# A change to a kernel

A Trainium2 kernel in raw Bass. Each change is traced through the code before it is run; then its result is given, and at the end why.

## The inputs

From the reference program:

~~~python
kernel_name = 'mk_lm_tower_d2_tok_ids1024_r4_cfcb1d'
~~~

The reference program's inputs, by name, type and shape:

~~~text
x: int32 [1, 2048]
L0_tok_emb_table: float32 [8000, 128]
L0_tok_W_word: float32 [128, 256]
L0_tok_b_word: float32 [256]
L0_tok_W_pos: float32 [128, 256]
L0_tok_b_pos: float32 [256]
L0_tok_gamma: float32 [256]
L0_tok_beta: float32 [256]
L0_attn_ln1_g: float32 [256]
L0_attn_ln1_b: float32 [256]
L0_attn_ln2_g: float32 [256]
L0_attn_ln2_b: float32 [256]
L0_attn_tm_mu_k: float32 [256]
L0_attn_tm_mu_v: float32 [256]
L0_attn_tm_mu_r: float32 [256]
L0_attn_time_decay: float32 [256]
L0_attn_time_first: float32 [256]
L0_attn_Wk: float32 [256, 256]
L0_attn_Wv: float32 [256, 256]
L0_attn_Wr: float32 [256, 256]
L0_attn_Wo: float32 [256, 256]
L0_attn_router_w: float32 [256, 8]
L0_attn_cm_mu_k: float32 [8, 256]
L0_attn_cm_mu_r: float32 [8, 256]
L0_attn_eWk: float32 [8, 256, 512]
L0_attn_eWv: float32 [8, 512, 256]
L0_attn_eWr: float32 [8, 256, 256]
L0_ffn_w_gate: float32 [704, 256]
L0_ffn_w_up: float32 [704, 256]
L0_ffn_w_down: float32 [256, 704]
L1_attn_Wq: float32 [256, 256]
L1_attn_Wk: float32 [256, 256]
L1_attn_Wv: float32 [256, 256]
L1_attn_Wo: float32 [256, 256]
L1_attn_Wg: float32 [256, 256]
L1_attn_bg: float32 [256]
L1_ffn_norm_scale: float32 [256]
L1_ffn_w_router: float32 [8, 256]
L1_ffn_w_up: float32 [8, 1024, 256]
L1_ffn_w_down: float32 [8, 256, 512]
~~~

## The kernel

This version passes the check below. Parts that the changes do not touch are left out, as marked.

~~~python
from contextlib import ExitStack
import numpy as np
import concourse.bass as bass
from concourse import mybir
ALU = mybir.AluOpType
ACT = mybir.ActivationFunctionType
AX_X = mybir.AxisListType.X
F32 = mybir.dt.float32
I32 = mybir.dt.int32
P = 128
S = 2048
D = 256
KT = D // P
NT = S // P
# ... lines 15 to 32 left out
Q_IDENT, Q_BEFORE, Q_SHIFT, Q_LAST, Q_CAUSAL, Q_ONES = range(6)
K_EVEN, K_ODD, K_MHALF = 0, 1, 2
K_REV = 3
K_TILE0 = K_REV + E
K_BLOCK = K_TILE0 + NS
K_LANE = K_BLOCK + HV // 2
K_TOKEN = K_LANE + P
NK = K_TOKEN + NT
class Tile:
    def __init__(self, turn, half, past=0, quarter=None):
        while half < 0:
            turn, half = turn - 1, half + 2
        while half > 1:
            turn, half = turn + 1, half - 2
        self.turn, self.half, self.past = turn, half, past
        self.i = turn * 2 + half
        self.peeled = isinstance(turn, int)
        self.quarter = quarter if quarter is not None else self.i % 4 if self.peeled else None
    def back(self, n):
        return Tile(self.turn, self.half - n, self.past, None if self.quarter is None else (self.quarter - n) % 4)
    def unshared(self):
        return Tile(self.turn, self.half)
    def older(self, n):
        return self.i >= n if self.peeled else True
def done(eng, sem, t, per=1):
    eng.wait_ge(sem, t.i * per + (t.past * per + per))
def freed(eng, sem, t, ago=2, per=1):
    if t.older(ago):
        eng.wait_ge(sem, t.i * per + (t.past - ago + 1) * per)
def landed(eng, sems, t, dmas=1):
    eng.wait_ge(sems[t.half], t.turn * (16 * dmas) + (t.past // 2 + 1) * 16 * dmas)
class Line:
    def __init__(self, eng, sem):
        self.eng, self.sem, self.n = eng, sem, 0
    def mark(self, ins):
        self.n += 1
        ins.then_inc(self.sem, 1)
    def link(self, ins):
        self.mark(ins)
        self.eng.wait_ge(self.sem, self.n)
class Chain:
    def __init__(self, eng, sem, per):
        self.eng, self.sem, self.per = eng, sem, per
    def start(self, t):
        self.base = t.i * self.per if self.per > 1 else t.i
        self.n = t.past * self.per
        self.last = self.n + self.per
    def mark(self, ins):
        self.n += 1
        ins.then_inc(self.sem, 1)
    def link(self, ins):
        self.mark(ins)
        self.eng.wait_ge(self.sem, self.base + self.n)
    def end(self):
        assert self.n == self.last, (self.n, self.last)
def walk(eng, tiles, stages, past=0, body=2):
    most = max(lag for lag, _ in stages)
    first = -(-(most + body) // body) * body
    for s in range(first):
        for lag, step in stages:
            if 0 <= s - lag < tiles:
                step(Tile(s // 2, s % 2, past).back(lag))
    with eng.Fori(first // body, tiles // body) as turn:
        for k in range(body):
            for lag, step in stages:
                step(Tile(turn * (body // 2), k, past, k % 4 if body == 4 else None).back(lag))
    for s in range(tiles, tiles + most):
        for lag, step in stages:
            if 0 <= s - lag < tiles:
                step(Tile(s // 2, s % 2, past).back(lag))
def tower(nc, a, out):
    ctx = ExitStack()
    with ctx:
        def sb(name, shape, dt=F32):
            return ctx.enter_context(nc.sbuf_tensor(name, shape, dt))
        def sem(name):
            return ctx.enter_context(nc.semaphore(name))
        def sem2(name):
            return [sem(f"{name}_{n}") for n in range(2)]
        bank = [ctx.enter_context(nc.psum_tensor(f"bank{n}", [P, 512], F32)) for n in range(8)]
        rows0 = nc.dram_tensor("rows0", [S, 2 * D], F32).ap()
        rows1 = nc.dram_tensor("rows1", [S, D], F32).ap()
# ... lines 115 to 124 left out
        ident, before = consts[:, Q_IDENT, :], consts[:, Q_BEFORE, :]
# ... lines 126 to 137 left out
        mean, rstd, var = stat[:, 0, :], stat[:, 1, :], stat[:, 2, :]
# ... lines 139 to 176 left out
        s_const = sem("consts_in")
        s_w = {n: sem(f"w_{n}_in") for n in ("tok", "att0", "exp0", "exp1")}
        s_fin = {n: sem(f"phase_{n}") for n in "ABCDEFGH"}
        def barrier(eng, name):
            eng.drain().then_inc(s_fin[name], 1)
            eng.wait_ge(s_fin[name], 5)
# ... lines 183 to 188 left out
        sA_idx, sA_emb, sA_pe = sem("A_index"), sem2("A_table_rows"), sem2("A_position_rows")
        sA_lk, sA_T, sA_Te = sem("A_leaky"), sem("A_transposed"), sem("A_transposed_out")
        sA_mm, sA_h, sA_st = sem("A_product"), sem("A_raw_h"), sem("A_stats")
        s_line = sem("vector_line")
        s_vecprep, s_zero, s_decay = sem("vector_constants"), sem("pool_set"), sem("decay_exp")
        sN_var, sN_pow = sem("norm_var"), sem("norm_pow")
# ... lines 195 to 198 left out
        B_mix = early(2, 3, KT, CH)
        B_kvr = cut(2, 3, KT, CH)
        B_s = cut(3 * KT, 1 + CH)
        B_d = shaped(w_gate0[:, 0:4 * KT * CH], 4, KT, CH)
        B_e = shaped(w_gate0[:, 4 * KT * CH:8 * KT * CH], 4, KT, CH)
        B_n = cut(2, KT, CH)
        B_y = early(2, KT, CH)
        sB_xn, sB_T, sB_x, sB_t = sem("B_xn"), sem("B_transposed"), sem("B_x"), sem("B_part")
        sB_mix, sB_mm, sB_kvr = sem("B_mixed"), sem("B_products"), sem("B_kvr")
        sB_d, sB_e, sB_y = sem("B_exponents"), sem("B_exps"), sem("B_y")
        sB_o, sB_r, sB_hu = sem("B_out_product"), sem("B_residual"), sem2("h_plus_u")
        sB_c1, sB_c2 = sem("B_steps_1"), sem("B_steps_2")
        sB_now, sB_inv = sem("B_present_part"), sem("B_inverse")
        fresh()
        C_n = cut(4, D)
        C_rows = cut(2, 2, D)
        C_T = cut(2, 2 * P)
        logits = cut(NT, E)
        rt = cut(8, NT, E)
        ramp = cut(2, NT + 8, E)
        pick = cut(8, NT)
        cmp_exp = cut(NS, E)
        texp_f = cut(NS)
        at_float = cut(2, 2 * NT)
        hot_tile = cut(2, NT, NS)
        hot_place = shaped(spare, 2, NT, P)
        C = [{k: sem(f"C_{k}") for k in ("rows", "T", "Te", "logit", "log_out", "shift", "before", "diff",
                                            "steps", "mask", "count", "slots", "tokens",
                                            "route_exp", "route_in")}
             | {"stored": sem2("C_stored")}] * 2
        fresh()
        X_g = cut(2, 2 * D)
        X_T = cut(2, 4, P)
        X_mix = cut(2, 4, P)
        X_r = cut(2, F)
        X_hT = cut(2, FK * P)
        X_sg = cut(2, F)
        X_y = cut(2, D)
        Z_g = shaped(spare, 2, 2, ZB, D)
        fresh()
        Z_o = cut(2, ZB, D)
        X = [{k: sem(f"X_{k}") for k in ("idx", "T", "Te", "mix", "mm1", "relu", "hT", "hTe", "mm2", "gate", "y")}
             | {"rows": sem2("X_rows"), "stored": sem2("X_stored")}] * 2
        Z = [{k: sem(f"Z_{k}") for k in ("idx", "add", "steps")}
             | {"rows": sem2("Z_rows"), "out": sem2("Z_out")}] * 2
        fresh()
        NG = 2 * FI // P
        DC = -(-FI // P)
        DL = FI - (DC - 1) * P
        HF = FI // 2
        QW = -(-(NG * D + KT * FI) // (NT * 16)) * 16
        early = part_of(w_val, 0)
        E_w = early(NT * QW)
        E_wgu, E_wd = E_w[:, 0:NG * D], E_w[:, NG * D:NG * D + KT * FI]
        E_wt, E_wq = early(QW), early(QW)
        E_wm = early(3, QW // 16)
        E_guT = shaped(w_ffn[:, 0:KT * 2 * FI], KT, 2 * FI)
        E_dT = shaped(w_ffn[:, KT * 2 * FI:], DC, D)
        E_x = cut(2, D)
# ... lines 258 to 268 left out
        sE_w, sE_we, sE_win = sem("E_weight_transposed"), sem("E_weight_out"), sem("E_weights_in")
        sE_qs, sE_hs = sem("E_rows_rounded"), sem("E_hidden_rounded")
        sE_wq, sE_cw = sem("E_weights_quantised"), sem("E_weight_steps")
        sE_q, sE_T, sE_Te, sE_gu = sem("E_quantised"), sem("E_transposed"), sem("E_transposed_out"), sem("E_gate_up")
        sE_sl, sE_h, sE_hT, sE_hTe = sem("E_silu"), sem("E_hidden"), sem("E_hidden_T"), sem("E_hidden_T_out")
        sE_dn, sE_add, sE_prod = sem("E_down"), sem("E_added"), sem("E_product_read")
        sE_c1, sE_c2, sE_c3 = sem("E_steps_1"), sem("E_steps_2"), sem("E_steps_3")
# ... lines 276 to 296 left out
        F_dn = cut(2, NH)
        sF = {k: sem(f"F_{k}") for k in ("win", "x", "T", "Te", "proj", "evac", "gz", "evac_v", "qf", "exp", "sp", "sT",
                                         "sTe", "sc", "pm", "num", "state", "stadd", "o", "oT",
                                         "oTe", "wo", "add", "c_sp", "c_o", "c_st", "c_y", "c_add", "c_g")}
        block = ctx.enter_context(nc.Block())
        V, G, M, A = nc.vector, nc.gpsimd, nc.tensor, nc.scalar
        @block.sync
        def _(sp):
            sp.dma_start(consts[:, :, :], a["squares"]).then_inc(s_const, 16)
            sp.dma_start(small[:, :], a["small"]).then_inc(s_const, 16)
            sp.dma_start(cols[:, :], a["cols"]).then_inc(s_const, 16)
            sp.dma_start(rows[:, :, :], a["rows"].partition_broadcast(P)).then_inc(s_const, 16)
            sp.dma_start(tokens[:, :], a["x"]).then_inc(s_const, 16)
            sp.dma_start(A_w[:, :, :], a["w_tok"]).then_inc(s_w["tok"], 16)
            sp.dma_start(A_b[0:2, :], a["b_tok"]).then_inc(s_w["tok"], 16)
            sp.dma_start(E_wgu, a["w_gu"]).then_inc(sE_win, 16)
            sp.dma_start(E_wd, a["w_dn"]).then_inc(sE_win, 16)
            sp.dma_start(w_att0[:, :, :, :], a["w_att0"]).then_inc(s_w["att0"], 16)
            sp.dma_start(w_rt[:, :, :, :], a["w_rt"]).then_inc(s_w["att0"], 16)
            def positions(t):
                freed(sp, sA_lk, t)
                sp.dma_start(A_in[:, t.half, P:2 * P], a["pe"][bass.ds(t.i * P, P), :]).then_inc(sA_pe[t.half], 16)
            walk(sp, NT, [(0, positions)])
            sp.dma_start(w_key, a["w_key"]).then_inc(s_w["exp0"], 16)
            barrier(sp, "A")
            barrier(sp, "B")
            sp.dma_start(w_val, a["w_val"]).then_inc(s_w["exp0"], 16)
# ... lines 324 to 330 stand in the diff
                    sp.dma_start(dram[bass.ds(t.i * P, P), :], src).then_inc(C[n]["stored"][t.half], 16)
                return step
            def rows_stored(n):
                for half in range(2):
                    sp.wait_ge(C[n]["stored"][half], 16 * NT // 2 * (n + 1))
            def store_results(n):
                def step(t):
                    done(sp, X[n]["y"], t)
                    sp.dma_start(result[n][bass.ds(t.i * P, P), :], X_y[:, t.half, :])\
                      .then_inc(X[n]["stored"][t.half], 16)
                walk(sp, NS, [(0, step)], n * NS)
                for half in range(2):
                    sp.wait_ge(X[n]["stored"][half], 16 * NS // 2 * (n + 1))
            walk(sp, NT, [(0, store_rows(0, rows0, 2 * D))])
            rows_stored(0)
            barrier(sp, "C")
            store_results(0)
            barrier(sp, "D")
            sp.wait_ge(Z[0]["add"], NT // ZB)
            sp.dma_start(w_up1, a["w_up1"]).then_inc(s_w["exp1"], 16)
            sp.dma_start(w_down1, a["w_down1"]).then_inc(s_w["exp1"], 16)
# ... lines 352 to 358 stand in the diff
            barrier(sp, "H")
            def store_out(b):
                done(sp, Z[1]["add"], b)
                sp.dma_start(out[bass.ds(b.i * (ZB * P), ZB * P), :].rearrange("(j p) d -> p j d", p=P),
                             Z_o[:, b.half, :, :]).then_inc(Z[1]["out"][b.half], 16)
            walk(sp, NT // ZB, [(0, store_out)], NT // ZB)
            for half in range(2):
                sp.wait_ge(Z[1]["out"][half], 16 * NT // ZB // 2)
        @block.gpsimd
        def _(pool):
            pool.wait_ge(s_const, 16 * 5)
            def gather_table(t):
                freed(pool, sA_lk, t)
                G.tensor_copy(idx_now[:, t.half, 0:1], tokens[:, bass.ds(t.i, 1)]).then_inc(sA_idx, 1)
                pool.drain()
                pool.indirect_dma_start(out=A_in[:, t.half, 0:P], out_offset=None, in_=a["emb"],
                                        in_offset=bass.IndirectOffsetOnAxis(ap=idx_now[:, t.half, 0:1], axis=0))\
                    .then_inc(sA_emb[t.half], 16)
            walk(pool, NT, [(0, gather_table)])
            def powers(n):
                pool.wait_ge(sN_var, n + 1)
                G.tensor_tensor(rstd, var, small[:, K_MHALF:K_MHALF + 1].broadcast_to([P, NT]), ALU.pow)\
                    .then_inc(sN_pow, 1)
            powers(0)
            powers(1)
            powers(2)
            barrier(pool, "A")
# ... lines 386 to 393 left out
            walk(pool, NC, [(2, mix_first), (2, mix_y)])
            def add_u(n):
                G.tensor_tensor(h[:, :, :], h[:, :, :], u[:, :, :], ALU.add).then_inc(sB_hu[n], 1)
            def gather_rows(n, dram, width):
                def step(t):
                    freed(pool, X[n]["T"], t)
                    G.tensor_copy(idx_now[:, t.half, 0:1], slot_tok[:, bass.ds(t.i, 1)]).then_inc(X[n]["idx"], 1)
                    pool.drain()
                    pool.indirect_dma_start(out=X_g[:, t.half, 0:width], out_offset=None, in_=dram,
                                            in_offset=bass.IndirectOffsetOnAxis(ap=idx_now[:, t.half, 0:1], axis=0))\
                        .then_inc(X[n]["rows"][t.half], 16)
                walk(pool, NS, [(0, step)], n * NS)
            def gather_results(n):
                def step(b):
                    freed(pool, Z[n]["add"], b)
                    G.tensor_copy(idx_back[:, b.half, :, :], slot[:, :, bass.ds(b.i * ZB, ZB)]).then_inc(Z[n]["idx"], 1)
                    pool.drain()
                    for j in range(ZB):
                        for k in range(2):
                            pool.indirect_dma_start(out=Z_g[:, b.half, k, j, :], out_offset=None, in_=result[n],
                                                    in_offset=bass.IndirectOffsetOnAxis(
                                                        ap=idx_back[:, b.half, k, j:j + 1], axis=0))\
                                .then_inc(Z[n]["rows"][b.half], 16)
                walk(pool, NT // ZB, [(0, step)], n * NT // ZB)
# ... lines 418 to 436 left out
            walk(pool, NT, [(0, scale_q), (1, scale_h)])
# ... lines 438 to 446 left out
            gather_rows(1, rows1, D)
# ... lines 448 to 450 left out
        def _(pe):
# ... lines 452 to 457 left out
            def tok_T(t):
                done(pe, sA_lk, t)
                freed(pe, sA_Te, t)
                for k in range(2):
                    ins = pe.transpose(bank[t.half][:, k * P:k * P + P], A_lk[:, t.half, k * P:k * P + P], ident)
# ... lines 463 to 469 left out
            walk(pe, NT, [(1, tok_mm), (0, tok_T)])
            pe.wait_ge(sE_wq, NT)
            pe.wait_ge(sA_Te, NT)
            for n in range(NG):
                if n >= 2:
                    pe.wait_ge(sE_we, n - 1)
                for k in range(KT):
                    ins = pe.transpose(bank[n % 2][:, k * P:k * P + P], E_wgu[:, n * D + k * P:n * D + k * P + P],
                                       ident)
                ins.then_inc(sE_w, 1)
            for c in range(DC):
# ... lines 481 to 483 left out
                for m in range(KT):
                    ins = pe.transpose(bank[n % 2][0:w, m * P:m * P + P], E_wd[:, m * FI + c * P:m * FI + c * P + w],
                                       ident)
# ... lines 487 to 489 left out
            def mix_T(c):
                done(pe, sB_xn, c)
                freed(pe, sB_x, c)
                for k in range(KT):
                    for j in range(TPC):
                        ins = pe.transpose(bank[c.half][:, k * CH + j * P:k * CH + j * P + P],
                                           B_xn[:, c.half, j, k * P:k * P + P], ident)
                ins.then_inc(sB_T, 1)
            def mix_mm(c):
                done(pe, sB_mix, c)
                freed(pe, sB_kvr, c, 1)
                for s in range(3):
                    for m in range(KT):
                        ins = product(bank[2 + s][:, m * CH:m * CH + CH],
                                      [(w_att0[:, s, k, m * P:m * P + P], B_mix[:, c.half, s, k, :])
                                       for k in range(KT)])
                ins.then_inc(sB_mm, 1)
            def mix_out(c):
                done(pe, sB_y, c)
                freed(pe, sB_r, c, 1)
                for j in range(TPC):
                    ins = product(bank[5 + j][:, 0:D],
                                  [(B_y[:, c.half, k, j * P:j * P + P], w_att0[:, 3, k, :]) for k in range(KT)])
                ins.then_inc(sB_o, 1)
            walk(pe, NC, [(3, mix_out), (1, mix_mm), (0, mix_T)])
            barrier(pe, "B")
            def rows_T(n):
                def step(t):
                    done(pe, C[n]["rows"], t)
# ... lines 519 to 525 stand in the diff
                        pairs = [(shift, C_n[:, t.quarter, :])]
                        if t.older(1):
                            pairs.append((last, C_n[:, t.back(1).quarter, :]))
                        product(bank[4 + t.half][:, 0:D], pairs).then_inc(C[0]["shift"], 1)
                return step
            def rows_logit(n):
                def step(t):
                    done(pe, C[n]["Te"], t)
                    freed(pe, C[n]["log_out"], t)
                    product(bank[2 + t.half][:, 0:E],
                            [(C_T[:, t.half, k * P:k * P + P], w_rt[:, n, k, :]) for k in range(KT)])\
                        .then_inc(C[n]["logit"], 1)
                return step
            def counts(n):
                pe.wait_ge(C[n]["mask"], n + 1)
                mask = rt[:, 4, :, :].rearrange("p t e -> p (t e)")
                pe.matmul(bank[6][:, 0:P], before, mask, start=True, stop=True)
                pe.matmul(bank[7][:, 0:P], ones, mask, start=True, stop=True).then_inc(C[n]["count"], 1)
            def slot_tokens(n):
                for k in range(2):
                    pe.wait_ge(C[n]["slots"], 2 * n + k + 1)
                    for t in range(NT):
                        ins = pe.matmul(bank[5][:, 0:NS], hot_place[:, k, t, :], hot_tile[:, k, t, :],
                                        start=k == 0 and t == 0, stop=k == 1 and t == NT - 1)
                ins.then_inc(C[n]["tokens"], 1)
            walk(pe, NT, [(1, rows_logit(0)), (0, rows_T(0))], body=4)
            counts(0)
# ... lines 553 to 555 left out
            def exp_T(n, cols_):
                def step(t):
                    landed(pe, X[n]["rows"], t)
                    freed(pe, X[n]["Te"], t)
                    for k in range(cols_):
                        ins = pe.transpose(bank[t.half][:, k * P:k * P + P], X_g[:, t.half, k * P:k * P + P], ident)
                    ins.then_inc(X[n]["T"], 1)
                return step
            def expert(eng, t):
                return eng.value_load(tile_exp[0:1, bass.ds(t.i, 1)], min_val=0, max_val=E - 1)
            def exp0_first(t):
# ... lines 567 to 570 left out
                product(bank[2 + t.half][:, 0:F],
                        [(X_mix[:, t.half, k, :], w_key[:, bass.ds(e * (KT * F) + k * F, F)]) for k in range(KT)])
                product(bank[6 + t.half][:, 0:D],
                        [(X_mix[:, t.half, 2 + k, :], w_gate0[:, bass.ds(e * (KT * D) + k * D, D)])
                         for k in range(KT)]).then_inc(X[0]["mm1"], 1)
            def exp_hT(n, ready, banks):
                def step(t):
# ... lines 578 to 580 left out
                    for k in range(FK):
                        ins = pe.transpose(b[:, k * P:k * P + P], X_r[:, t.half, k * P:k * P + P], ident)
                    ins.then_inc(X[n]["hT"], 1)
                return step
            def exp0_second(t):
                e = expert(pe, t)
                done(pe, X[0]["hTe"], t)
                product(bank[6 + t.half][:, D:2 * D],
                        [(X_hT[:, t.half, k * P:k * P + P], w_val[:, bass.ds(e * (FK * D) + k * D, D)])
                         for k in range(FK)]).then_inc(X[0]["mm2"], 1)
            walk(pe, NS, [(0, exp_T(0, 4)), (2, exp_hT(0, X[0]["relu"], [bank[4], bank[5]])),
                          (1, exp0_first), (2, exp0_second)])
            barrier(pe, "D")
            def ffn_T(t):
                done(pe, sE_q, t)
                freed(pe, sE_Te, t, 1)
                for k in range(KT):
                    ins = pe.transpose(bank[0][:, k * P:k * P + P], E_q[:, t.half, k * P:k * P + P], ident)
# ... lines 599 to 606 left out
            def ffn_hT(t):
                done(pe, sE_h, t)
                freed(pe, sE_hTe, t, 1)
                for c in range(DC):
                    w = P if c < DC - 1 else DL
                    ins = pe.transpose(bank[5 + c // 4][0:w, c % 4 * P:c % 4 * P + P],
                                       E_hq[:, t.half, c * P:c * P + w], ident)
# ... lines 614 to 620 left out
            walk(pe, NT, [(1, ffn_gu), (2, ffn_hT), (2, ffn_dn), (0, ffn_T)])
            barrier(pe, "E")
            pe.wait_ge(sF["win"], 16)
            def att_T(t):
# ... lines 625 to 627 left out
                for k in range(KT):
                    ins = pe.transpose(bank[0][:, k * P:k * P + P], F_x[:, t.half, k * P:k * P + P], ident)
                ins.then_inc(sF["T"], 1)
# ... lines 631 to 641 left out
            def att_sT(t):
                done(pe, sF["sp"], t)
                freed(pe, sF["qf"], t, 1)
                for k in range(2 * KT):
                    ins = pe.transpose(bank[3][:, k * P:k * P + P], F_sp[:, t.half, k * P:k * P + P], ident)
# ... lines 647 to 660 left out
            def att_num(t):
                if t.older(1):
                    done(pe, sF["stadd"], t.back(1))
# ... lines 664 to 668 left out
                for k in range(KT):
                    pe.matmul(bank[4][:, k * (HV // 2):(k + 1) * (HV // 2)], F_qf[:, t.half, k * P:k * P + P],
                              F_S[:, k, :], start=(k == 0), stop=False, skip_group_check=True)
                for hd in range(NH):
                    ins = pe.matmul(bank[4][:, hd * VW:hd * VW + VW], F_p[:, hd * P:hd * P + P],
                                    F_v[:, t.half, hd, :], start=False, stop=(hd == NH - 1), skip_group_check=True)
                ins.then_inc(sF["num"], 1)
            def att_state(t):
                for k in range(KT):
                    ins = pe.matmul(bank[5][:, k * (HV // 2):(k + 1) * (HV // 2)],
                                    F_sp[:, t.half, D + k * P:D + k * P + P],
                                    F_v[:, t.half, k * (NH // 2):(k + 1) * (NH // 2), :].rearrange("p a b -> p (a b)"),
                                    start=True, stop=True)
                ins.then_inc(sF["state"], 1)
            def att_oT(t):
                done(pe, sF["o"], t)
                if not t.peeled or t.i + 3 < NT:
                    done(pe, sF["Te"], t.back(-3))
                for k in range(KT):
                    ins = pe.transpose(bank[0][:, D + k * P:D + k * P + P], F_o[:, t.half, k * P:k * P + P], ident)
                ins.then_inc(sF["oT"], 1)
            def att_wo(t):
                done(pe, sF["oTe"], t)
                if not t.peeled or t.i + 1 < NT:
                    done(pe, sF["pm"], t.back(-1))
                product(bank[6][:, 0:D], [(F_oT[:, t.half, k * P:k * P + P], F_w[:, k, 4 * D:5 * D])
                                          for k in range(KT)]).then_inc(sF["wo"], 1)
# ... lines 696 to 702 stand in the diff
            pe.wait_ge(s_w["exp1"], 32)
            def exp1_first(t):
                e = expert(pe, t)
                done(pe, X[1]["Te"], t)
                freed(pe, X[1]["relu"], t)
                for b in range(2):
                    ins = product(bank[2 + 2 * t.half + b][:, 0:F],
                                  [(X_T[:, t.half, k, :], w_up1[:, bass.ds(e * (KT * 2 * F) + k * 2 * F + b * F, F)])
                                   for k in range(KT)])
                ins.then_inc(X[1]["mm1"], 1)
            def exp1_second(t):
                e = expert(pe, t)
                done(pe, X[1]["hTe"], t)
                freed(pe, X[1]["y"], t, 1)
                product(bank[7][:, 0:D],
                        [(X_hT[:, t.half, k * P:k * P + P], w_down1[:, bass.ds(e * (FK * D) + k * D, D)])
                         for k in range(FK)]).then_inc(X[1]["mm2"], 1)
            walk(pe, NS, [(0, exp_T(1, 2)), (2, exp_hT(1, X[1]["relu"], [bank[6], bank[6]])),
                          (1, exp1_first), (2, exp1_second)], NS)
            barrier(pe, "H")
        @block.scalar
        def _(act):
            act.wait_ge(s_const, 16 * 5)
            A.activation(negdecay[:, :], cols[:, C_DECAY:C_DECAY + KT], ACT.Exp).then_inc(s_decay, 1)
            def tok_Te(t):
                done(act, sA_T, t)
                freed(act, sA_mm, t)
                A.activation(A_T[:, t.half, :], bank[t.half][:, 0:2 * P], ACT.Copy).then_inc(sA_Te, 1)
            def tok_h(t):
                done(act, sA_mm, t)
                A.activation(h[:, bass.ds(t.i, 1), :].rearrange("p a b -> p (a b)"), bank[2 + t.half][:, 0:D],
                             ACT.Copy).then_inc(sA_h, 1)
            walk(act, NT, [(1, tok_h), (0, tok_Te)])
# ... lines 736 to 745 left out
            def mix_x(c):
                done(act, sB_T, c)
                freed(act, sB_mix, c)
                if c.older(1):
                    done(act, sB_x, c.back(1), 1)
# ... lines 751 to 758 left out
            def mix_part(c):
                done(act, sB_x, c)
                freed(act, sB_mm, c)
                for s in range(3):
                    for k in range(KT):
                        ins = A.activation(B_mix[:, c.half, s, k, :], B_x[:, c.half, k, 0:CH], ACT.Copy,
                                           scale=omcols[:, 2 * s + k:2 * s + k + 1])
                ins.then_inc(sB_t, 1)
            def mix_kvr(c):
                done(act, sB_mm, c)
                freed(act, sB_y, c)
                for s in range(3):
                    ins = A.activation(B_kvr[:, c.half, s, :, :].rearrange("p a b -> p (a b)"), bank[2 + s][:, :],
                                       ACT.Exp if s == 2 else ACT.Copy, scale=-1.0 if s == 2 else 1.0)
                ins.then_inc(sB_kvr, 1)
            def mix_exp(c):
                done(act, sB_d, c)
                freed(act, sB_y, c, 1)
                A.activation(B_e[:, :, :, :].rearrange("p a b c -> p (a b c)"),
                             B_d[:, :, :, :].rearrange("p a b c -> p (a b c)"), ACT.Exp).then_inc(sB_e, 1)
            walk(act, NC, [(2, mix_exp), (1, mix_kvr), (0, mix_x), (0, mix_part)])
            barrier(act, "B")
            def rows_Te(n):
                def step(t):
                    done(act, C[n]["T"], t)
                    freed(act, C[n]["logit"], t)
                    A.activation(C_T[:, t.half, :], bank[t.half][:, 0:2 * P], ACT.Copy).then_inc(C[n]["Te"], 1)
                    if n == 0:
                        done(act, C[0]["shift"], t)
                        if t.older(2):
                            landed(act, C[0]["stored"], t.back(2))
                        A.activation(C_rows[:, t.half, 1, :], bank[4 + t.half][:, 0:D], ACT.Copy)\
                            .then_inc(C[0]["before"], 1)
                return step
            def log_out(n):
                def step(t):
                    done(act, C[n]["logit"], t)
                    A.activation(logits[:, bass.ds(t.i, 1), :].rearrange("p a b -> p (a b)"),
                                 bank[2 + t.half][:, 0:E], ACT.Copy).then_inc(C[n]["log_out"], 1)
                return step
            def route_exp(n):
                act.wait_ge(C[n]["route_in"], n + 1)
                if n == 0:
                    A.activation(rt[:, 0, :, :], rt[:, 1, :, :], ACT.Exp).then_inc(C[n]["route_exp"], 1)
                else:
                    A.activation(pick[:, 5, :], pick[:, 4, :], ACT.Exp).then_inc(C[n]["route_exp"], 1)
            walk(act, NT, [(1, log_out(0)), (0, rows_Te(0))])
            route_exp(0)
            barrier(act, "C")
            def exp_Te(n, cols_):
                def step(t):
                    done(act, X[n]["T"], t)
                    freed(act, X[n]["mix"] if n == 0 else X[n]["mm1"], t)
                    A.activation(X_T[:, t.half, 0:cols_, :].rearrange("p a b -> p (a b)"),
                                 bank[t.half][:, 0:cols_ * P], ACT.Copy).then_inc(X[n]["Te"], 1)
                return step
            def exp_hTe(n, func, banks):
                def step(t):
                    done(act, X[n]["hT"], t)
                    freed(act, X[n]["mm2"], t)
                    A.activation(X_hT[:, t.half, :], banks[t.half][:, :], func).then_inc(X[n]["hTe"], 1)
# ... lines 820 to 824 left out
            walk(act, NS, [(3, exp0_gate), (2, exp_hTe(0, ACT.Square, [bank[4], bank[5]])), (0, exp_Te(0, 4))])
# ... lines 826 to 842 left out
            walk(act, NT, [(1, ffn_silu), (2, ffn_hTe), (0, ffn_Te)])
            barrier(act, "E")
            def att_Te(t):
                done(act, sF["T"], t)
# ... lines 847 to 854 left out
            def att_evac_v(t):
                freed(act, sF["state"], t)
                if not t.older(2):
# ... lines 858 to 885 left out
            walk(act, NT, [(4, att_oTe), (0, att_Te), (2, att_sTe), (1, att_evac), (1, att_evac_v), (1, att_exps)])
            barrier(act, "F")
            walk(act, NT, [(1, log_out(1)), (0, rows_Te(1))], NT)
# ... lines 889 to 894 left out
            walk(act, NS, [(2, exp_hTe(1, ACT.Copy, [bank[6], bank[6]])), (1, exp1_silu), (0, exp_Te(1, 2))], NS)
            barrier(act, "H")
        @block.vector
        def _(dve):
            line = Line(dve, s_line)
            def tile_of(x, t):
                return x[:, bass.ds(t, 1), :].rearrange("p a b -> p (a b)")
            def norm(n, eps, square=False):
# ... lines 903 to 915 left out
                line.link(V.tensor_tensor(tmp_a, rstd, rstd, ALU.mult))
                line.link(V.tensor_tensor(tmp_a, tmp_a, var, ALU.mult))
                line.link(V.tensor_scalar(tmp_a, tmp_a, -0.5, 1.5, ALU.mult, ALU.add))
                line.link(V.tensor_tensor(rstd, rstd, tmp_a, ALU.mult))
# ... lines 920 to 924 left out
            def stats_of(x):
                every_tile(lambda t: V.bn_stats(st[:, bass.ds(t, 1), :].rearrange("p a b -> p (a b)"), tile_of(x, t)))
            def centre(dst, src):
                every_tile(lambda t: V.tensor_scalar(tile_of(dst, t), tile_of(src, t), mean[:, bass.ds(t, 1)],
                                                     rstd[:, bass.ds(t, 1)], ALU.subtract, ALU.mult))
# ... lines 930 to 953 left out
            def leaky(t):
                landed(dve, sA_emb, t)
                landed(dve, sA_pe, t)
# ... lines 957 to 959 left out
            def stats_a(t):
                done(dve, sA_h, t)
                V.bn_stats(st[:, bass.ds(t.i, 1), :].rearrange("p a b -> p (a b)"), tile_of(h, t.i)).then_inc(sA_st, 1)
            w_links = Chain(dve, sE_cw, QUANT_LINKS)
            def quantise_weights(t):
                w_links.start(t)
                if not t.older(1):
                    dve.wait_ge(sE_win, 32)
                piece = E_w[:, bass.ds(t.i * QW, QW)]
                quantise(w_links.link, piece, E_wq, E_wt, E_wm, QW, piece).then_inc(sE_wq, 1)
                w_links.end()
            walk(dve, NT, [(0, leaky), (2, stats_a), (0, quantise_weights)])
# ... lines 972 to 990 left out
            def mix_xn(c):
                freed(dve, sB_T, c)
                for j in range(TPC):
                    at = c.i * TPC + j
                    ins = V.tensor_scalar(B_xn[:, c.half, j, :], tile_of(u, at), mean[:, bass.ds(at, 1)],
                                          rstd[:, bass.ds(at, 1)], ALU.subtract, ALU.mult)
# ... lines 997 to 1007 left out
            def mix_one(c):
# ... lines 1009 to 1011 left out
                if c.older(1):
# ... lines 1013 to 1037 left out
            def mix_two(c):
                two.start(c)
                done(dve, sB_e, c)
                if c.older(1):
# ... lines 1042 to 1061 left out
            def mix_res(c):
                done(dve, sB_o, c)
                for j in range(TPC):
                    x = tile_of(u, c.i * TPC + j)
                    ins = V.tensor_tensor(x, x, bank[5 + j][:, 0:D], ALU.add)
                ins.then_inc(sB_r, 1)
            walk(dve, NC, [(2, mix_one), (3, mix_res), (1, mix_mix), (0, mix_xn), (2, mix_two)])
# ... lines 1069 to 1073 left out
            def rows_n0(t):
                rows_steps.start(t)
                freed(dve, C[0]["shift"], t, 3)
                x = C_n[:, t.quarter, :]
                rows_steps.link(V.tensor_scalar(x, tile_of(u, t.i), mean[:, bass.ds(t.i, 1)],
                                                rstd[:, bass.ds(t.i, 1)], ALU.subtract, ALU.mult))
# ... lines 1080 to 1082 left out
            def rows_diff(t):
                done(dve, C[0]["before"], t)
                V.tensor_tensor(C_rows[:, t.half, 0, :], C_n[:, t.quarter, :], C_rows[:, t.half, 1, :],
                                ALU.subtract).then_inc(C[0]["diff"], 1)
            def route(n):
# ... lines 1088 to 1132 left out
                for s in range(4):
                    src, dst = ramp[:, s % 2, :, :], ramp[:, 1 - s % 2, :, :]
                    line.link(V.tensor_tensor(dst[:, 8:8 + NT, :], src[:, 8:8 + NT, :],
                                              src[:, 8 - (1 << s):8 - (1 << s) + NT, :], ALU.add))
# ... lines 1137 to 1175 left out
            walk(dve, NT, [(0, rows_n0), (1, rows_diff)], body=4)
# ... lines 1177 to 1179 left out
            def exp0_mix(t):
                e = dve.value_load(tile_exp[0:1, bass.ds(t.i, 1)], min_val=0, max_val=E - 1)
                done(dve, X[0]["Te"], t)
                freed(dve, X[0]["mm1"], t)
                for s, first in enumerate((C_CMK, C_CMR)):
                    for k in range(KT):
                        ins = V.scalar_tensor_tensor(X_mix[:, t.half, 2 * s + k, :], X_T[:, t.half, k, :],
                                                     cols[:, bass.ds(e * KT + (first + k), 1)],
# ... lines 1188 to 1194 left out
            def exp0_y(t):
                done(dve, X[0]["gate"], t)
                if t.older(2):
                    landed(dve, X[0]["stored"], t.back(2))
                V.tensor_tensor(X_y[:, t.half, :], bank[6 + t.half][:, D:2 * D], X_sg[:, t.half, 0:D], ALU.mult)\
                    .then_inc(X[0]["y"], 1)
            walk(dve, NS, [(3, exp0_y), (0, exp0_mix), (1, exp0_relu)])
            barrier(dve, "D")
            def back(n):
                steps = Chain(dve, Z[n]["steps"], ZB)
                def step(b):
                    steps.start(b)
                    landed(dve, Z[n]["rows"], b, 2 * ZB)
                    if n == 1 and b.older(2):
                        landed(dve, Z[1]["out"], b.unshared().back(2))
                    for k in range(2):
                        for j in range(ZB):
                            at = b.i * ZB + j
                            y = tile_of(h, at) if n == 0 else Z_o[:, b.half, j, :]
                            ins = V.scalar_tensor_tensor(y, Z_g[:, b.half, k, j, :], weight[:, k, bass.ds(at, 1)],
                                                         y if k else tile_of(h, at), ALU.mult, ALU.add)
                            if k == 0:
                                steps.mark(ins)
                        if k == 0:
                            dve.wait_ge(Z[n]["steps"], steps.base + steps.n)
                    ins.then_inc(Z[n]["add"], 1)
                    steps.end()
                return step
            walk(dve, NT // ZB, [(0, back(0))])
# ... lines 1224 to 1228 left out
            def ffn_q(t):
                row_links.start(t)
                row_links.link(V.tensor_scalar(E_x[:, t.half, :], tile_of(h, t.i), mean[:, bass.ds(t.i, 1)],
                                               rstd[:, bass.ds(t.i, 1)], ALU.subtract, ALU.mult))
# ... lines 1233 to 1248 left out
            def add_bank(b, ready, added, steps):
                def step(t):
                    done(dve, ready, t)
                    x = tile_of(h, t.i)
                    V.tensor_tensor(x, x, bank[b][:, 0:D], ALU.add).then_inc(added, 1)
                    done(dve, added, t)
                    V.bn_stats(st[:, bass.ds(t.i, 1), :].rearrange("p a b -> p (a b)"), x).then_inc(steps, 1)
                return step
            walk(dve, NT, [(3, add_bank(7, sE_dn, sE_add, sE_c3)), (0, ffn_q), (1, ffn_h)])
# ... lines 1258 to 1260 left out
            def att_x(t):
                freed(dve, sF["T"], t)
                V.tensor_scalar(F_x[:, t.half, :], tile_of(h, t.i), mean[:, bass.ds(t.i, 1)],
                                rstd[:, bass.ds(t.i, 1)], ALU.subtract, ALU.mult).then_inc(sF["x"], 1)
# ... lines 1265 to 1282 left out
                V.scalar_tensor_tensor(qs, ez, 1e-6, qs, ALU.add, ALU.mult).then_inc(sF["sp"], 1)
# ... lines 1284 to 1293 left out
            def att_stadd(t):
                done(dve, sF["state"], t)
                V.tensor_tensor(F_St[:, :, :], bank[5][:, 0:HV].rearrange("p (a b) -> p a b", a=KT),
                                small[:, K_BLOCK:K_BLOCK + HV // 2].unsqueeze(1).broadcast_to([P, KT, HV // 2]),
                                ALU.mult).then_inc(sF["c_st"], 1)
                done(dve, sF["c_st"], t)
                V.tensor_tensor(F_S[:, :, :], F_S[:, :, :], F_St[:, :, :], ALU.add).then_inc(sF["stadd"], 1)
            o_steps = Chain(dve, sF["c_o"], 2)
            def att_o(t):
                o_steps.start(t)
                done(dve, sF["num"], t)
                freed(dve, sF["oT"], t)
                n = bank[4][:, 0:HV].rearrange("p (a b) -> p a b", a=NH)
                dn = F_dn[:, t.half, :]
                o_steps.link(V.tensor_scalar(dn, n[:, :, DH], 1e-6, None, ALU.add))
                o_steps.link(V.reciprocal(dn, dn))
                V.tensor_tensor(F_o[:, t.half, :].rearrange("p (a b) -> p a b", a=NH), n[:, :, 0:DH],
                                dn.unsqueeze(2).broadcast_to([P, NH, DH]), ALU.mult).then_inc(sF["o"], 1)
                o_steps.end()
            dve.wait_ge(s_zero, 2)
            walk(dve, NT, [(0, att_x), (3, att_pm), (2, att_sp),
                           (4, add_bank(6, sF["wo"], sF["add"], sF["c_add"])), (3, att_o), (3, att_stadd),
                           (1, att_gz)])
            dve.wait_ge(sF["c_add"], NT)
            barrier(dve, "F")
            norm(6, 1e-5)
            centre(u, h)
# ... lines 1321 to 1332 stand in the diff
            def exp1_prod(t):
                done(dve, X[1]["gate"], t)
                freed(dve, X[1]["hT"], t)
                V.tensor_tensor(X_r[:, t.half, :], X_sg[:, t.half, :], bank[2 + 2 * t.half][:, :], ALU.mult)\
                    .then_inc(X[1]["relu"], 1)
            def exp1_y(t):
                done(dve, X[1]["mm2"], t)
                if t.older(2):
                    landed(dve, X[1]["stored"], t.back(2))
                V.tensor_copy(X_y[:, t.half, :], bank[7][:, 0:D]).then_inc(X[1]["y"], 1)
            walk(dve, NS, [(1, exp1_prod), (2, exp1_y)], NS)
            barrier(dve, "H")
            walk(dve, NT // ZB, [(0, back(1))], NT // ZB)
def kernel(**inputs):
    import concourse.bacc as bacc
    from concourse.bass_utils import run_bass_kernel_spmd
    x = {k: np.asarray(v) for k, v in inputs.items()}
    def inner(w, rows_first=True):
        *lead, k, n = w.shape
        w = w.reshape(*lead, k // P, P, n)
        return np.ascontiguousarray(np.moveaxis(w, -2, 0))
    def tr(w):
        return np.swapaxes(w, -1, -2)
    def col(v):
        return v.reshape(-1, P).T
    i, j = np.arange(P)[:, None], np.arange(P)[None, :]
    squares = np.stack([i == j, i < j, i + 1 == j, (i == P - 1) & (j == 0), i <= j, i >= 0 * j], 1).astype(np.float32)
# ... lines 1360 to 1368 left out
    half = x["L0_tok_emb_table"].shape[1]
# ... lines 1370 to 1382 left out
    give("x", x["x"].reshape(NT, P).T)
# ... lines 1384 to 1406 left out
~~~

## The check

Each version is built for the chip and then run in the instruction-level simulator with its race detector on. The run must end, and the outputs must be finite and agree with the reference within bounds. A version can fail by a data race, a semaphore race, a deadlock, NaN or inf, wrong values, a read of memory that it has not written, or a refusal by the build. The simulator fills memory that was never written with NaN and refuses most reads of bytes that still belong to an earlier tile.

## Change 1, to the kernel above

~~~diff
--- before.py
+++ after.py
@@ -324,7 +324,7 @@
             sp.dma_start(w_gate0, a["w_gate0"]).then_inc(s_w["exp0"], 16)
             def store_rows(n, dram, width):
                 def step(t):
-                    src = C_rows[:, t.half, :, :] if n == 0 else C_n[:, t.half, :]
+                    src = C_rows[:, t.half, :, :] if n == 0 else C_n[:, t.quarter, :]
                     done(sp, C[n]["diff"] if n == 0 else C[n]["rows"], t)
                     if n == 0:
                         src = src.rearrange("p a b -> p (a b)")
@@ -352,7 +352,7 @@
             barrier(sp, "E")
             sp.dma_start(F_w[:, :, :], a["w_att1"]).then_inc(sF["win"], 16)
             barrier(sp, "F")
-            walk(sp, NT, [(0, store_rows(1, rows1, D))], NT)
+            walk(sp, NT, [(0, store_rows(1, rows1, D))], NT, body=4)
             rows_stored(1)
             barrier(sp, "G")
             store_results(1)
@@ -519,7 +519,7 @@
                     freed(pe, C[n]["Te"], t)
                     for k in range(KT):
                         ins = pe.transpose(bank[t.half][:, k * P:k * P + P],
-                                           C_n[:, t.half if n else t.quarter, k * P:k * P + P], ident)
+                                           C_n[:, t.quarter, k * P:k * P + P], ident)
                     ins.then_inc(C[n]["T"], 1)
                     if n == 0:
                         freed(pe, C[0]["before"], t)
@@ -696,7 +696,7 @@
             walk(pe, NT, [(3, att_scores), (4, att_oT), (1, att_proj(0)), (0, att_T), (4, att_wo), (3, att_num),
                           (3, att_state), (2, att_sT), (1, att_proj(1))])
             barrier(pe, "F")
-            walk(pe, NT, [(1, rows_logit(1)), (0, rows_T(1))], NT)
+            walk(pe, NT, [(1, rows_logit(1)), (0, rows_T(1))], NT, body=4)
             counts(1)
             slot_tokens(1)
             barrier(pe, "G")
@@ -1321,12 +1321,12 @@
             stats_of(u)
             norm(7, 1e-6, square=True)
             def rows_n1(t):
-                freed(dve, C[1]["T"], t)
-                if t.older(2):
-                    landed(dve, C[1]["stored"], t.back(2))
-                V.scalar_tensor_tensor(C_n[:, t.half, :], tile_of(u, t.i), rstd[:, bass.ds(t.i, 1)],
+                freed(dve, C[1]["T"], t, 4)
+                if t.older(4):
+                    landed(dve, C[1]["stored"], t.back(4))
+                V.scalar_tensor_tensor(C_n[:, t.quarter, :], tile_of(u, t.i), rstd[:, bass.ds(t.i, 1)],
                                        rows[:, R_NORM, :], ALU.mult, ALU.mult).then_inc(C[1]["rows"], 1)
-            walk(dve, NT, [(0, rows_n1)], NT)
+            walk(dve, NT, [(0, rows_n1)], NT, body=4)
             dve.wait_ge(C[1]["log_out"], 2 * NT)
             route(1)
             barrier(dve, "G")
~~~

### Trace

1. The diff, hunk by hunk.
 - `store_rows`: for n=1 the DMA source becomes `C_n[:, t.quarter, :]` instead of `t.half`.
 - sp walk in phase G: `body=4`, same past `NT`.
 - `rows_T`: the transpose source is always `C_n[:, t.quarter, ...]`; banks 0/1 stay on `t.half`.
 - pe walk: `body=4`.
 - `rows_n1`: destination slot `t.quarter`; wait on `C[1]["T"]` with ago 4; wait on `C[1]["stored"]` for `t.back(4)`.
 - dve walk: `body=4`.
 - Constants: NT=16, `C_n = cut(4, D)`, and `C = [{...}] * 2`, so C[0] and C[1] are the same semaphores.

2. Do the three walks agree on quarters? On sp and dve most=0, so first=4: tiles 0..3 are peeled and `Fori(1, 4)` covers 4..15. A peeled tile has quarter `i % 4`. A looped one is `Tile(turn * 2, k, 16, k)`. With turn=1, k=3, half 3 normalises to turn 3, half 1, i=7, quarter 3. On pe most=1, so first = ceil(5/4)*4 = 8: s=0..7 are peeled, `Fori(2, 4)` covers 8..15, and the tail s=16 is `Tile(8,0).back(1)`: turn 7, half 1, i=15, quarter (0-1)%4=3. For k=0 inside the loop, `rows_logit` gets quarter 3 but uses only `t.half`. All three engines name slot i%4 for tile i.

3. Is slot i%4 in bounds, and written before it is read? `C_n` has four slots. The dve writes slot i%4 and increments `rows`. Both pe (`done(pe, C[n]["rows"], t)`) and sp (`done(sp, ... C[n]["rows"], t)`) wait for i+17. With 16 increments left by the first pass, that is reached by the write of tile i itself. The increments of `rows` in the first pass stand in omitted lines, but this wait value is not changed. Reads follow writes.

4. Are slots 2 and 3 free at the start of phase G? The first four dve tiles carry no wait. `barrier(dve, "F")` precedes them, with drains on all five engines. `C_n` was cut as four slots and phase C used all four. The arena addresses stand in omitted lines; the printed ones show no live tensor placed in slots 2 and 3.

5. Does the write of tile i wait for the transpose of tile i-4? `freed(dve, C[1]["T"], t, 4)` waits for `t.i + (16 - 4 + 1)` = i+13. For i=4 that is 17: 16 old plus tile 0's. For i=9 it is 22, tile 5's; for i=15 it is 28, tile 11's. pe increments `T` from its last transpose, and matmuls complete in program order. The pe reads of a slot are ordered before its reuse.

6. Does act still match on body=2? `rows_Te(1)` and `log_out(1)` use `t.half` and `t.i` only, on banks 0/1 and 2/3. pe waits `freed(pe, C[n]["Te"], t)` and `freed(pe, C[n]["log_out"], t)`, both ago 2 and untouched. PSUM use does not change, and the wait counts depend on i, not on body.

7. Does the write of tile i wait for the store of tile i-4? `landed(dve, C[1]["stored"], t.back(4))` waits on `sems[t.half]` for `(turn-2)*16 + (16 // 2 + 1) * 16`, i.e. (turn+7)*16. Each half semaphore stands at 8*16 = 128 after phase C.
 - Tile 4: turn 2, half 0, wait 144.
 - Tile 8: turn 4, wait 176.
 - Tile 14: turn 7, wait 224.
 Store of tile 0 accounts for 128→144 and store of tile 2 for 144→160. The nominal count is right.

8. Which DMAs can be incrementing `stored[0]` when tile 4 waits for 144? Before the change, tile 2 waited for store 0 before `rows` could reach 19, and sp issued store 2 only after 19. So at most one store per half semaphore was in flight. Now tiles 0..3 are written with no stored wait at all. sp then runs:
 - tile 0: `rows` ≥ 17, store of slot 0 onto `stored[0]`;
 - tile 1: ≥ 18, slot 1 onto `stored[1]`;
 - tile 2: ≥ 19, slot 2 onto `stored[0]`;
 - tile 3: ≥ 20, slot 3 onto `stored[1]`.
 Nothing in `step` on sp waits for store 0 before store 2 is issued.

9. Could timing or the queue close that gap? A [128,256] fp32 write by dve takes well under a microsecond, while the Trainium skill's DMA page gives about 2 µs fixed time per DMA. Stores 0 and 2 therefore overlap. Both come from SP, but the same page says completion on the hardware-generated path is not FIFO per issuing engine. It warns explicitly that two DMAs in flight on one semaphore let a wait for 16·(k+1) pass early, because the later DMA's engines fill the count. Queue order gives nothing here.

10. Does another wait on dve cover store 0? The only other wait before `V.scalar_tensor_tensor(C_n[:, 0, :], ...)` of tile 4 is `T` ≥ 17, a pe event that says nothing of the DMA. So 144 on `stored[0]` can be made up of some of store 0's 16 increments and some of store 2's, and slot 0 may be overwritten while engines of store 0 still read it. The same holds for tile 5 on `stored[1]` (stores 1 and 3), for tile 8 waiting 176 for store 4 with store 6 possibly in flight, and on to tile 15.

11. Does the rest of the kernel rely on the same pattern? `store_results` pairs with `landed(... t.back(2))`, one in flight per half. In phase C, act waits `landed(act, C[0]["stored"], t.back(2))` before `before`, which gates `diff` and then the store: one in flight again. `rows_stored(1)` waits for the total, 16*8*2 = 256, which is sound whatever the order. The new wait is the only printed partial count with two DMAs in flight.

12. Could it hang? dve tile 4 needs store 0 and transpose 0, which depend only on earlier rows; pe's waits are on act. No cycle appears. The operands keep the dtypes, shapes and partitions they had, so the build has no new reason to refuse.

13. Weighing. Slot indices, `T` counts and bounds hold. The fault is depth four in `C_n` against a two-way `stored` semaphore. It is first met at tile 4 of phase G, where the wait for 144 can be met by increments of store 0 or store 2. The consequent overwrite of slot 0 is a data race, but it follows from the ambiguous wait, so the semaphore race is expected to be reported first. If the simulator completes one queue's DMAs strictly in order and its detector accepts that, the version would pass with right values. The forecast is a semaphore race.

Verdict before the run: it fails with a semaphore race (chance of passing: 20 in 100).

### Result

The version failed with a semaphore race.

~~~text
SemaphoreRace: DVE (I-8261) waits for semaphore $163 C_stored_0 >= 144, which can be met by SP (I-184) (incremented it to 144) and also by SP (I-188) (incremented it to 160): on hardware the wait may pass after either.
~~~

## Trying a fix

Steps 8 and 10 found it: DVE's wait for C_stored_0 >= 144 in `rows_n1` counts store 0 (I-184, to 144), while SP's store 2 (I-188, to 160) is unordered. SP must see store i-2 landed before issuing store i; the four slots can stay.

~~~diff
--- before.py
+++ after.py
@@ -327,4 +327,6 @@
                     src = C_rows[:, t.half, :, :] if n == 0 else C_n[:, t.quarter, :]
                     done(sp, C[n]["diff"] if n == 0 else C[n]["rows"], t)
+                    if n == 1 and t.older(2):
+                        landed(sp, C[1]["stored"], t.back(2))
                     if n == 0:
                         src = src.rearrange("p a b -> p (a b)")
~~~

SP now waits for 144 before it issues store 2, so the increments to 160 are ordered after those the DVE wait counts; every later tile and the other half follow alike. The wait needs only an earlier store of SP itself, so no cycle arises, and no semaphore or space is added. What remains is a fault the first one hid, such as slots 2 and 3 of `C_n` meeting a tensor placed in a left-out line. Chance of passing: 90 in 100.

The patched version passed the check.

The run confirms that ordering SP's stores two tiles apart removes the race, and that no second fault shows in the check; the patched version was not run on a chip. It cures the fault and keeps the four slots. It gives up overlap between two stores on one half. "SP must see store i-2 landed" is too strong: four `stored` semaphores picked by `t.quarter`, with the waits recounted, would be another place to mend.

## Why change 1 failed

The DMA page of the Trainium skill warns that a later DMA's engines can fill a partial count meant for an earlier one. A later DMA's increments that the wait does not count are safe only when they are ordered after the wait, or after the increments that the wait counts; store 2's were ordered after neither. Tiles four apart share a slot, but tiles two apart share a semaphore. Before the change, `t.back(2)` in `rows_n1` held tile 2's write, and so store 2, until store 0 had landed.

By that page engines finish independently, so a chip could overwrite slot 0 while store 0 still reads it.

The trace in hindsight. The forecast was right. Steps 8 to 10 decided it and hold. Tiles 8 and 14 wait for 176 and 224, as steps 10 and 7 count.

Step 4 rested on left-out arena lines, and step 3 on the left-out increments of `rows` in the first pass; the patched version passed with both unchanged. The first result settles step 13's doubt for this wait, whether the checker would accept the increments of stores 0 and 2 as ordered because they share a queue: it does not. Step 12's reading, no hang and no build refusal, agrees with the patched version's pass.

To carry over. When a buffer fed to DMAs is deepened, count how many DMAs can be in flight on each completion semaphore before every partial wait. If slots are reused every four tiles but semaphores every two, the wait distance alone does not identify the store that landed.
